# A change to a kernel

A Trainium2 kernel in Tile for eight cores. Each change is traced through the code before it is run; then its result is given, and at the end why.

## The inputs

From the reference program:

~~~python
kernel_name = 'mk_xattn_ffn_d1_seqx_r2_265ded'
~~~

The reference program's inputs, by name, type and shape, before any split over the cores:

~~~text
x: bfloat16 [2, 2048, 512]
ctx_768: bfloat16 [2, 77, 384]
L0_xattn_norm_g: bfloat16 [512]
L0_xattn_norm_b: bfloat16 [512]
L0_xattn_tnorm_g: bfloat16 [384]
L0_xattn_tnorm_b: bfloat16 [384]
L0_xattn_Wq: bfloat16 [512, 512]
L0_xattn_bq: bfloat16 [512]
L0_xattn_Wk: bfloat16 [384, 512]
L0_xattn_bk: bfloat16 [512]
L0_xattn_Wv: bfloat16 [384, 512]
L0_xattn_bv: bfloat16 [512]
L0_ffn_U1: bfloat16 [512, 128]
L0_ffn_V1: bfloat16 [128, 2048]
L0_ffn_b1: bfloat16 [2048]
L0_ffn_U2: bfloat16 [2048, 128]
L0_ffn_V2: bfloat16 [128, 512]
L0_ffn_b2: bfloat16 [512]
~~~

## The kernel

This version passes the check below.

~~~python
import ml_dtypes
import numpy as np
import concourse.bass as bass
from concourse import mybir
from concourse.libnrt import PhysicalAddress, get_dma_mask_from_physical, logical_to_physical_core_id
BF = mybir.dt.bfloat16
F32 = mybir.dt.float32
AX = mybir.AxisListType
ALU = mybir.AluOpType
AF = mybir.ActivationFunctionType
ENG = mybir.EngineType
H, HD, N, D, L = 16, 32, 77, 512, 384
HN = H * N
NCH = 10
EPS = 1e-5
PAIRS = 2
TOK = 256
def input_shard_spec():
    return {"x": ("core_a", ("core_b", "hbm"), None), "ctx_768": ("core_a", None, None)}
def _route(arm):
    rank = arm.logical % 8
    root = logical_to_physical_core_id((arm.logical - rank) % 128, arm.node_id_4 & 1, trn_type="TRN2")
    return rank, PhysicalAddress.from_phys(root), get_dma_mask_from_physical(arm.pa.phys % 128, root)
def _arrivals(arm):
    me = arm.pa.phys % 128
    n = 0
    for r in range(1, 8):
        src = logical_to_physical_core_id((arm.logical + r) % 128, arm.node_id_4 & 1, trn_type="TRN2")
        n += bin(get_dma_mask_from_physical(src, me)).count("1")
    return n
def _chunk_heads(c):
    h0 = (128 * c) // N
    h1 = min((128 * c + 127) // N, H - 1)
    return h0, h1 - h0 + 1
def _consts():
    ident = np.eye(128, dtype=np.float32)
    vmask = np.zeros((128, 30), np.float32)
    sel = np.zeros((128, NCH * 128), np.float32)
    for c in range(NCH):
        h0, nh = _chunk_heads(c)
        for p in range(128):
            col = 128 * c + p
            if col < HN:
                vmask[p, 3 * c + col // N - h0] = 1.0
                sel[col // N, col] = -1.0
    rep = np.zeros((128, 3 * N), np.float32)
    for n in range(3 * N):
        rep[n % N, n] = 1.0
    early = np.concatenate([ident, vmask], axis=1)
    late = np.concatenate([sel, rep, np.ones((128, 1), np.float32)], axis=1)[0:N]
    return early.astype(ml_dtypes.bfloat16), late.astype(ml_dtypes.bfloat16)
GSPAN = [(0, 3), (2, 5), (4, 8), (7, 10)]
KW = 564
SEG = [(0, 6), (6, 12), (12, 16)]
def kernel(tc, ins, outs):
    nc = tc.nc
    out = outs[0]
    x = ins["x"]
    ctx = ins["ctx_768"]
    w = {k.replace("L0_xattn_", "").replace("L0_ffn_", "f_"): v for k, v in ins.items()}
    of = out.rearrange("b (c i p) d -> p (b c) i d", p=128, i=4)
    early, late = _consts()
    cst_d = nc.inline_tensor(early, name="kconsts")
    lat_d = nc.inline_tensor(late, name="kconsts2")
    with (
        tc.sbuf_pool(name="const", bufs=1) as cp,
        tc.sbuf_pool(name="work", bufs=2) as wp,
        tc.sbuf_pool(name="small", bufs=6) as sp,
        tc.psum_pool(name="pa", bufs=2) as pa_,
        tc.psum_pool(name="pd", bufs=2) as pd_,
        tc.psum_pool(name="py", bufs=4) as py,
    ):
        class Alternate:
            n = 0
            both = True
            def tile(self, shape, dt, tag, name="pt"):
                p = (pa_, pd_)[self.n % 2] if self.both else pa_
                self.n += 1
                return p.tile(shape, dt, tag=tag, name=name)
        pp = Alternate()
        x_sb = [cp.tile([128, D], BF, name=f"x{i}") for i in range(4)]
        vec1 = cp.tile([18, 128], BF, name="vec1")
        vec2 = cp.tile([16, 128], BF, name="vec2")
        where = {"norm_g": (vec1, 0), "norm_b": (vec1, 4), "tnorm_g": (vec1, 8), "tnorm_b": (vec1, 11), "bq": (vec1, 14), "f_b1": (vec2, 0)}
        def load_vec(eng, nm):
            v, r = where[nm]
            n = w[nm].shape[0] // 128
            eng.dma_start(out=v[r:r + n, :], in_=w[nm].rearrange("(a b) -> a b", b=128))
        ctx_sb = cp.tile([N, L], BF, name="ctx")
        cst = cp.tile([128, 158], BF, name="cst")
        ident = cst[:, 0:128]
        vmask = cst[:, 128:158]
        wk = cp.tile([128, 3, D], BF, name="wk")
        wq = cp.tile([128, 4, D], BF, name="wq")
        wv = cp.tile([128, 3, D], BF, name="wv")
        sel = cp.tile([128, NCH * 128], BF, name="sel")
        rep = cp.tile([N, 3 * N + 1], BF, name="rep")
        bk = cp.tile([1, D], BF, name="bk")
        bv = cp.tile([1, D], BF, name="bv")
        u1 = cp.tile([128, 4, 128], BF, name="u1")
        v1 = cp.tile([128, 2048], BF, name="v1")
        u2 = cp.tile([128, 16, 128], BF, name="u2")
        v2 = cp.tile([128, D], BF, name="v2")
        b2 = cp.tile([128, D], BF, name="b2")
        zero = cp.tile([128, D], BF, name="zero")
        mhalf = cp.tile([128, 3], F32, name="mhalf")
        ones = cp.tile([1, 128], BF, name="ones")
        kz = cp.tile([128, 4 * KW], BF, name="kz")
        xnT = [cp.tile([128, 4, TOK], BF, name=f"xnT{j}") for j in range(PAIRS)]
        xh = [cp.tile([128, D], BF, name=f"xh{i}") for i in range(4)]
        qTs = [cp.tile([128, 4, TOK], BF, name=f"qT{j}") for j in range(PAIRS)]
        ch = cp.tile([N, L], BF, name="ch")
        vblk = cp.tile([128, 30, HD + 1], BF, name="vblk")
        cT = cp.tile([128, 3, N], BF, name="cT")
        vs = cp.tile([N, D], BF, name="vs")
        vcol1 = cp.tile([128, 18], F32, name="vcol1")
        vcol2 = cp.tile([128, 16], F32, name="vcol2")
        x1 = [cp.tile([128, D], BF, name=f"x1_{i}") for i in range(4)]
        xb = [cp.tile([128, D], F32, name=f"xb{i}") for i in range(4)]
        mT = [cp.tile([128, TOK], BF, name=f"mT{j}") for j in range(PAIRS)]
        eT = [cp.tile([128, NCH, TOK], BF, name=f"eT{j}") for j in range(PAIRS)]
        b1z = cp.tile([128, 2048], BF, name="b1z")
        onesq = cp.tile([128, 128], BF, name="onesq")
        u1c = cp.tile([128, 4, 128], BF, name="u1c")
        mean = cp.tile([128, 128], BF, name="mean")
        x1T = [cp.tile([128, 4, 128], BF, name=f"x1T{i}") for i in range(4)]
        pr = [cp.tile([128, 128], BF, name=f"pr{i}") for i in range(4)]
        pT = [cp.tile([128, 128], BF, name=f"pT{i}") for i in range(4)]
        gT = [cp.tile([128, 16, 128], BF, name=f"g{i}") for i in range(4)]
        qF = [cp.tile([128, 128], BF, name=f"qF{i}") for i in range(4)]
        obuf = [cp.tile([128, D], BF, name=f"o{i}") for i in range(4)]
        recv = [cp.tile([128, 8, D], BF, name=f"recv{i}") for i in range(4)]
        def col(nm, k):
            v, r = where[nm]
            return (vcol1 if v is vec1 else vcol2)[:, r + k:r + k + 1]
        def loads():
            sy, ac, po = nc.sync, nc.scalar, nc.gpsimd
            def xl(eng, i):
                eng.dma_start(out=x_sb[i][:], in_=x[0, i * 128:(i + 1) * 128, :])
            xl(sy, 0)
            ac.dma_start(out=ctx_sb[:], in_=ctx[0])
            xl(sy, 1)
            ac.dma_start(out=cst[:], in_=cst_d[:, :])
            load_vec(sy, "norm_g")
            load_vec(sy, "norm_b")
            load_vec(ac, "tnorm_g")
            load_vec(ac, "tnorm_b")
            load_vec(po, "bq")
            po.dma_start(out=bk[:], in_=w["bk"].rearrange("(o d) -> o d", o=1))
            po.dma_start(out=wk[:], in_=w["Wk"].rearrange("(k p) d -> p k d", p=128))
            sy.dma_start(out=wq[:], in_=w["Wq"].rearrange("(k p) d -> p k d", p=128))
            xl(sy, 2)
            xl(sy, 3)
            load_vec(sy, "f_b1")
            sy.dma_start(out=wv[:], in_=w["Wv"].rearrange("(k p) d -> p k d", p=128))
            sy.dma_start(out=bv[:], in_=w["bv"].rearrange("(o d) -> o d", o=1))
            sy.dma_start(out=sel[0:H, :], in_=lat_d[0:H, 0:NCH * 128])
            sy.dma_start(out=rep[:], in_=lat_d[:, NCH * 128:NCH * 128 + 3 * N + 1])
            sy.dma_start(out=u1[:], in_=w["f_U1"].rearrange("(k p) r -> p k r", p=128))
            sy.dma_start(out=v1[:], in_=w["f_V1"][:, :])
            sy.dma_start(out=b2[:], in_=w["f_b2"][:].partition_broadcast(128))
            sy.dma_start(out=u2[:], in_=w["f_U2"].rearrange("(k p) r -> p k r", p=128))
            sy.dma_start(out=v2[:], in_=w["f_V2"][:, :])
        def setup():
            nc.vector.memset(zero[:], 0.0)
            nc.vector.memset(mhalf[:], -0.5)
            nc.vector.memset(ones[:], 1.0)
            nc.vector.memset(mean[:], -1.0 / D)
            nc.vector.memset(sel[:], 0.0)
            nc.vector.memset(kz[:], 0.0)
        def gelu_table():
            nc.scalar.activation(dummy[:], mhalf[:, 0:1], AF.Gelu_apprx_tanh)
        dummy = cp.tile([128, 1], F32, name="dummy")
        def setup2():
            nc.scalar.activation(dummy[:], mhalf[:, 0:1], AF.Exp)
            busy(10)
        def busy(n):
            wu = pp.tile([128, D], F32, tag="a", name="wu")
            for r in range(n):
                nc.tensor.matmul(wu[:], lhsT=zero[:, 0:128], rhs=zero[:], start=True, stop=True)
        def ln_stats(srcs, p, ab):
            n = len(srcs)
            st = sp.tile([128, 3, 6], F32, tag="st", name="st")
            mv = sp.tile([128, 3, 2], F32, tag="mv", name="mv")
            ve = sp.tile([128, 3], F32, tag="ve", name="ve")
            rs = sp.tile([128, 3], F32, tag="rs", name="rs")
            for i, src in enumerate(srcs):
                nc.vector.bn_stats(out=st[:p[i], i, :], in_=src)
            for i in range(n):
                nc.vector.bn_aggr(out=mv[:p[i], i, :], in_=st[:p[i], i, :])
            nc.vector.tensor_scalar(ve[:p[0], 0:n], mv[:p[0], 0:n, 1], ab[0], ab[1], op0=ALU.mult, op1=ALU.add)
            nc.gpsimd.tensor_tensor(rs[:p[0], 0:n], ve[:p[0], 0:n], mhalf[:p[0], 0:n], op=ALU.pow)
            return [(mv[:p[i], i, 0:1], rs[:p[i], i:i + 1]) for i in range(n)]
        def ln_apply(dst, src, mr, eng=None):
            mu, rs = mr
            (eng or nc.vector).tensor_scalar(dst, src, mu, rs, op0=ALU.subtract, op1=ALU.mult)
        XAB = (1.0 + EPS, EPS * EPS)
        def vectors1():
            vps = pp.tile([128, 1024], BF, tag="a")
            nc.tensor.transpose(vps[:, 0:18], vec1[:], ident[0:18, 0:18])
            nc.vector.tensor_copy(vcol1[:], vps[:, 0:18])
        def vectors2():
            vps = pp.tile([128, 1024], BF, tag="a")
            nc.tensor.transpose(vps[:, 0:16], vec2[:], ident[0:16, 0:16])
            nc.vector.tensor_copy(vcol2[:], vps[:, 0:16])
        def xT(j, act):
            for kk in range(2):
                ps = py.tile([128, 4, TOK], BF, tag="y", name="xps")
                for t in range(2):
                    for k in range(2):
                        nc.tensor.transpose(ps[:, k, t * 128:(t + 1) * 128], xh[2 * j + t][:, (2 * kk + k) * 128:(2 * kk + k + 1) * 128], ident)
                for k in range(2 * kk, 2 * kk + 2):
                    if kk in act:
                        nc.scalar.activation(xnT[j][:, k, :], ps[:, k % 2, :], AF.Identity, bias=col("norm_b", k), scale=col("norm_g", k))
                    else:
                        nc.vector.tensor_scalar(xnT[j][:, k, :], ps[:, k % 2, :], col("norm_g", k), col("norm_b", k), op0=ALU.mult, op1=ALU.add)
        def q_proj(j, g):
            ps = py.tile([128, TOK], F32, tag="y", name="qps")
            for k in range(4):
                nc.tensor.matmul(ps[:], lhsT=wq[:, k, g * 128:(g + 1) * 128], rhs=xnT[j][:, k, :], start=(k == 0), stop=(k == 3))
            nc.scalar.activation(qTs[j][:, g, :], ps[:], AF.Identity, bias=col("bq", g), scale=1.0)
        def ctx_T():
            cps = pp.tile([128, 8, 128], BF, tag="a")
            for k in range(3):
                nc.tensor.transpose(cps[:, k, 0:N], ch[:, k * 128:(k + 1) * 128], ident[0:N, 0:N])
            for k in range(3):
                nc.vector.tensor_scalar(cT[:, k, :], cps[:, k, 0:N], col("tnorm_g", k), col("tnorm_b", k), op0=ALU.mult, op1=ALU.add)
        def k_proj():
            kv = kz[:].rearrange("p (g c) -> p g c", c=KW)
            for gg in range(2):
                kps = py.tile([128, 4, 128], F32, tag="y", name="kps")
                for g in range(2):
                    nc.tensor.matmul(kps[:, g, 0:N], lhsT=bk[:, (2 * gg + g) * 128:(2 * gg + g + 1) * 128], rhs=ones[:, 0:N], start=(g == 0), stop=False, skip_group_check=True)
                for g in range(2):
                    for k in range(3):
                        nc.tensor.matmul(kps[:, g, 0:N], lhsT=wk[:, k, (2 * gg + g) * 128:(2 * gg + g + 1) * 128], rhs=cT[:, k, :], start=False, stop=(k == 2), skip_group_check=True)
                for h in range(4):
                    dst = kv[HD * h:HD * h + HD, 2 * gg:2 * gg + 2, N * h:N * h + N]
                    nc.scalar.copy(dst, kps[HD * h:HD * h + HD, 0:2, 0:N])
        def v_proj():
            vp = py.tile([128, D], F32, tag="y", name="vp")
            for k in range(3):
                nc.tensor.matmul(vp[0:N], lhsT=cT[:, k, :], rhs=wv[:, k, :], start=(k == 0), stop=False)
            nc.tensor.matmul(vp[0:N], lhsT=ones[:, 0:N], rhs=bv[:], start=False, stop=True)
            nc.scalar.copy(vs[:], vp[0:N])
        def v_blocks(half):
            ns = 15 - half
            rp = py.tile([128, D], F32, tag="y", name="rp")
            for q in range(5):
                c = 5 * half + q
                h0, _ = _chunk_heads(c)
                nh = min(3, H - h0)
                s = (128 * c) % N
                nc.tensor.matmul(rp[:, 96 * q:96 * q + 32 * nh], lhsT=rep[:, s:s + 128], rhs=vs[:, 32 * h0:32 * (h0 + nh)], start=True, stop=True)
            nc.vector.tensor_tensor(
                vblk[:, 15 * half:15 * half + ns, 0:HD], rp[:, 0:32 * ns].rearrange("p (h d) -> p h d", d=HD),
                vmask[:, 15 * half:15 * half + ns].unsqueeze(2).broadcast_to([128, ns, HD]), op=ALU.mult)
        last_exp = [None]
        mxs = {}
        def s_seg(j, t, q):
            a, b = SEG[q]
            if q == 0:
                mxs[j, t] = sp.tile([128, H], BF, tag="mx", name="mx")
            ps = pp.tile([128, 512], F32, tag="a")
            h = a
            while h < b:
                e = min(b, (h // 4 + 1) * 4)
                g = h // 4
                o = KW * g - 4 * N * g
                nc.tensor.matmul(ps[:, (h - a) * N:(e - a) * N], lhsT=qTs[j][:, g, t * 128:(t + 1) * 128], rhs=kz[:, o + h * N:o + e * N], start=True, stop=True)
                h = e
            nc.vector.reduce_max(out=mxs[j, t][:, a:b], in_=ps[:, 0:(b - a) * N].rearrange("p (h n) -> p h n", n=N), axis=AX.X)
        def max_T(j):
            mp = pp.tile([H, 1024], BF, tag="a")
            for t in range(2):
                nc.tensor.transpose(mp[:, t * 128:(t + 1) * 128], mxs[j, t][:], ident)
            nc.vector.tensor_copy(mT[j][0:H, :], mp[:, 0:TOK])
        def scores_exp(j, c0):
            ps = pp.tile([128, 2, TOK], F32, tag="a")
            for c in (c0, c0 + 1):
                o = ps[:, c - c0]
                first = True
                for g in range(4):
                    a, b = GSPAN[g]
                    if a <= c < b:
                        s = 512 * g + (c - 2 * g) * 128
                        nc.tensor.matmul(o, lhsT=kz[:, s:s + 128], rhs=qTs[j][:, g, :], start=first, stop=False)
                        first = False
                nc.tensor.matmul(o, lhsT=sel[:, c * 128:(c + 1) * 128], rhs=mT[j][:], start=False, stop=True)
            last_exp[0] = nc.scalar.activation(eT[j][:, c0:c0 + 2, :], ps[:], AF.Exp, scale=float(1.0 / np.sqrt(HD)))
        yps = {}
        def pv(i):
            j, t = i // 2, i % 2
            yp = yps[i] = [py.tile([128, 8, HD + 1], F32, tag="y", name=f"yp{hf}") for hf in range(2)]
            started = [False, False]
            for c in range(NCH):
                h0, nh = _chunk_heads(c)
                for hf in range(2):
                    a, b = max(h0, 8 * hf), min(h0 + nh, 8 * hf + 8)
                    if a >= b:
                        continue
                    last = (c == NCH - 1) if hf else (b == 8 and (128 * (c + 1) >= 8 * N))
                    nc.tensor.matmul(
                        yp[hf][:, a - 8 * hf:b - 8 * hf, :].rearrange("p h d -> p (h d)"),
                        lhsT=eT[j][:, c, t * 128:(t + 1) * 128],
                        rhs=vblk[:, 3 * c + a - h0:3 * c + b - h0, :].rearrange("p h d -> p (h d)"),
                        start=not started[hf], stop=last, skip_group_check=True)
                    started[hf] = True
        def recip(i):
            ri = sp.tile([128, H], F32, tag="ri", name="ri")
            for hf in range(2):
                nc.vector.reciprocal(out=ri[:, 8 * hf:8 * hf + 8].unsqueeze(2), in_=yps[i][hf][:, :, HD:HD + 1])
            return ri, wp.tile([128, H, HD], BF, tag="ys", name="ys")
        def scale(i, hf, ry):
            ri, ys = ry
            nc.vector.tensor_tensor(ys[:, 8 * hf:8 * hf + 8, :], yps[i][hf][:, :, 0:HD], ri[:, 8 * hf:8 * hf + 8].unsqueeze(2).broadcast_to([128, 8, HD]), op=ALU.mult)
        def resid(i, ry):
            (nc.gpsimd if i > 1 else nc.vector).tensor_tensor(x1[i][:], ry[1][:].rearrange("p h d -> p (h d)"), x_sb[i][:], op=ALU.add)
        def residual_bias(i):
            nc.gpsimd.tensor_tensor(xb[i][:], x1[i][:], b2[:], op=ALU.add)
        class Stats:
            def __init__(self, src):
                self.src = src
                self.st = sp.tile([128, 6], F32, tag="st1", name="st1")
                self.mv = sp.tile([128, 2], F32, tag="mv1", name="mv1")
                self.ve = sp.tile([128, 1], F32, tag="ve1", name="ve1")
                self.rs = sp.tile([128, 1], F32, tag="rs1", name="rs1")
            def bn(self):
                nc.vector.bn_stats(out=self.st[:], in_=self.src)
            def aggr(self):
                nc.vector.bn_aggr(out=self.mv[:], in_=self.st[:])
            def rstd(self):
                nc.vector.tensor_scalar(self.ve[:], self.mv[:, 1:2], 1.0, EPS, op0=ALU.mult, op1=ALU.add)
                nc.gpsimd.tensor_tensor(self.rs[:], self.ve[:], mhalf[:, 0:1], op=ALU.pow)
        hps = {}
        def center_u1():
            ps = pp.tile([128, 128], F32, tag="a", name="cps1")
            for k in range(4):
                nc.tensor.matmul(ps[:], lhsT=mean[:], rhs=u1[:, k, :], start=(k == 0), stop=(k == 3))
            nc.vector.tensor_tensor(u1c[:], u1[:], ps[:].unsqueeze(1).broadcast_to([128, 4, 128]), op=ALU.add)
        def x1_T(i, eng):
            ps = py.tile([128, 8, 128], BF, tag="y", name="hps")
            for k in range(4):
                nc.tensor.transpose(ps[:, k, :], x1[i][:, k * 128:(k + 1) * 128], ident)
            if eng is nc.scalar:
                nc.scalar.copy(x1T[i][:], ps[:, 0:4, :])
            else:
                nc.vector.tensor_copy(x1T[i][:], ps[:, 0:4, :])
        def p_mm(i, st):
            ps = py.tile([128, 128], F32, tag="y", name="pps")
            for k in range(4):
                nc.tensor.matmul(ps[:], lhsT=x1T[i][:, k, :], rhs=u1c[:, k, :], start=(k == 0), stop=(k == 3))
            nc.vector.tensor_scalar(pr[i][:], ps[:], st.rs[:], None, op0=ALU.mult)
        qps = {}
        def p_T(i):
            ps = py.tile([128, 1024], BF, tag="y", name="pTp")
            nc.tensor.transpose(ps[:, 0:128], pr[i][:], ident)
            nc.vector.tensor_copy(pT[i][:], ps[:, 0:128])
        hd = []
        def hidden_banks():
            for d in range(2):
                hd.append(pd_.tile([128, 4, 128], F32, tag="a", name=f"hd{d}"))
                nc.tensor.matmul(hd[d][:].rearrange("p a b -> p (a b)"), lhsT=zero[:, 0:128], rhs=zero[:], start=True, stop=True)
        def seed(q):
            nc.vector.tensor_copy(hd[q // 2][:], vcol2[:, 4 * q:4 * q + 4].unsqueeze(2).broadcast_to([128, 4, 128]))
        def v1_gelu(i, q, mode):
            hp = hd[q // 2] if mode == "D" else pp.tile([128, 4, 128], F32, tag="a", name="hp")
            for f in range(4 * q, 4 * q + 4):
                nc.tensor.matmul(hp[:, f % 4, :], lhsT=v1[:, f * 128:(f + 1) * 128], rhs=pT[i][:], start=(mode != "D"), stop=(mode != "T"), skip_group_check=(mode == "D"))
                if mode == "T":
                    nc.tensor.matmul(hp[:, f % 4, :], lhsT=b1z[:, f * 128:(f + 1) * 128], rhs=onesq[:], start=False, stop=True)
            if mode != "A":
                nc.scalar.activation(gT[i][:, 4 * q:4 * q + 4, :], hp[:], AF.Gelu_apprx_tanh)
            else:
                for f in range(4 * q, 4 * q + 4):
                    nc.scalar.activation(gT[i][:, f, :], hp[:, f % 4, :], AF.Gelu_apprx_tanh, bias=col("f_b1", f), scale=1.0)
        def u2_mm(i, q):
            if q == 0:
                qps[i] = py.tile([128, 128], F32, tag="y", name="qp")
            for f in range(4 * q, 4 * q + 4):
                nc.tensor.matmul(qps[i][:], lhsT=u2[:, f, :], rhs=gT[i][:, f, :], start=(f == 0), stop=(f == 15))
        def q_copy(i):
            nc.vector.tensor_copy(qF[i][:], qps[i][:])
        def v2_out(i):
            op = py.tile([128, D], F32, tag="y", name="op")
            nc.tensor.matmul(op[:], lhsT=qF[i][:], rhs=v2[:], start=True, stop=True)
            nc.vector.tensor_tensor(obuf[i][:], op[:], xb[i][:], op=ALU.add)
        with tc.collective(replica_groups=[list(range(8))], shared_outs=[r[:] for r in recv], sems=4) as cc:
            def send(i):
                for arm in tc.SwitchCoreId([ENG.Pool, ENG.SP], n=256):
                    rank, pa, mask = _route(arm)
                    if rank != 0:
                        cc.remote_dma(recv[i][:, rank, :], obuf[i][:], remote_sem=cc.sems[i], pid=pa.pnc, routing_id=pa.rid, dma_engine_mask=mask)
                    else:
                        if i == 0:
                            cc.wait_entry_barrier(synchronizes=[r[:] for r in recv])
                        cc.wait_inc(cc.sems[i], _arrivals(arm), acquire=[recv[i][:]])
                        nc.sync.dma_start(out=of[:, 0, i], in_=obuf[i][:])
                        nc.sync.dma_start(out=of[:, 1:8, i], in_=recv[i][:, 1:8])
            with tc.manual_schedule(engines={ENG.PE, ENG.Activation, ENG.DVE, ENG.Pool, ENG.SP}):
                setup()
                loads()
                setup2()
                n = ln_stats([x_sb[0][:], x_sb[1][:]], (128, 128), XAB)
                nk = ln_stats([ctx_sb[:]], (N,), (1.0, EPS))
                ln_apply(xh[0][:], x_sb[0][:], n[0])
                ln_apply(xh[1][:], x_sb[1][:], n[1])
                vectors1()
                ln_apply(ch[:], ctx_sb[:], nk[0])
                busy(2)
                xT(0, (0,))
                ctx_T()
                busy(3)
                q_proj(0, 0)
                q_proj(0, 1)
                n = ln_stats([x_sb[2][:], x_sb[3][:]], (128, 128), XAB)
                nc.gpsimd.tensor_copy(vblk[:, :, HD:HD + 1], vmask.unsqueeze(2))
                nc.gpsimd.memset(onesq[:], 1.0)
                nc.gpsimd.memset(b1z[:], 0.0)
                nc.gpsimd.dma_start(out=b1z[0:1, :], in_=w["f_b1"].rearrange("(o d) -> o d", o=1))
                for j in range(PAIRS):
                    nc.gpsimd.memset(mT[j][:], 0.0)
                k_proj()
                q_proj(0, 2)
                ln_apply(xh[2][:], x_sb[2][:], n[0])
                ln_apply(xh[3][:], x_sb[3][:], n[1])
                s_seg(0, 0, 0)
                q_proj(0, 3)
                xT(1, (0, 1))
                s_seg(0, 0, 1)
                s_seg(0, 0, 2)
                s_seg(0, 1, 0)
                s_seg(0, 1, 1)
                v_proj()
                s_seg(0, 1, 2)
                q_proj(1, 0)
                max_T(0)
                q_proj(1, 1)
                scores_exp(0, 0)
                q_proj(1, 2)
                v_blocks(0)
                v_blocks(1)
                q_proj(1, 3)
                center_u1()
                scores_exp(0, 2)
                s_seg(1, 0, 0)
                scores_exp(0, 4)
                s_seg(1, 0, 1)
                s_seg(1, 0, 2)
                scores_exp(0, 6)
                s_seg(1, 1, 0)
                s_seg(1, 1, 1)
                scores_exp(0, 8)
                s_seg(1, 1, 2)
                pv(0)
                pv(1)
                max_T(1)
                ra = recip(0)
                scale(0, 0, ra)
                scale(0, 1, ra)
                scores_exp(1, 0)
                rb = recip(1)
                resid(0, ra)
                sa = Stats(x1[0][:])
                scale(1, 0, rb)
                sa.bn()
                scale(1, 1, rb)
                sa.aggr()
                resid(1, rb)
                sa.rstd()
                scores_exp(1, 2)
                scores_exp(1, 4)
                x1_T(0, nc.scalar)
                sb = Stats(x1[1][:])
                sb.bn()
                scores_exp(1, 6)
                p_mm(0, sa)
                vectors2()
                sb.aggr()
                sb.rstd()
                scores_exp(1, 8)
                x1_T(1, nc.vector)
                gelu_table()
                p_T(0)
                pv(2)
                p_mm(1, sb)
                F = (("T", "A", "T", "A"), ("D", "A", "D", "A"), ("D", "A", "D", "A"), ("D", "T", "D", "T"))
                pp.both = False
                v1_gelu(0, 0, F[0][0])
                pv(3)
                v1_gelu(0, 1, F[0][1])
                hidden_banks()
                rc = recip(2)
                scale(2, 0, rc)
                scale(2, 1, rc)
                resid(2, rc)
                residual_bias(0)
                p_T(1)
                rd = recip(3)
                scale(3, 0, rd)
                scale(3, 1, rd)
                resid(3, rd)
                residual_bias(1)
                sc = Stats(x1[2][:])
                sc.bn()
                sc.aggr()
                sc.rstd()
                sd = Stats(x1[3][:])
                seq = [(i, q) for i in range(4) for q in range(4)]
                for n, (i, q) in enumerate(seq):
                    if n + 2 < 16:
                        i2, q2 = seq[n + 2]
                        v1_gelu(i2, q2, F[i2][q2])
                    u2_mm(i, q)
                    if q == 3:
                        q_copy(i)
                    if F[i][q] == "D" and i < 3:
                        seed(q)
                    if q == 0 and i > 0:
                        v2_out(i - 1)
                        send(i - 1)
                    if n == 0:
                        x1_T(2, nc.vector)
                        seed(0)
                        sd.bn()
                        sd.aggr()
                        sd.rstd()
                        residual_bias(2)
                        residual_bias(3)
                    if n == 1:
                        seed(2)
                    if n == 2:
                        p_mm(2, sc)
                    if n == 3:
                        x1_T(3, nc.vector)
                    if n == 4:
                        p_T(2)
                    if n == 6:
                        p_mm(3, sd)
                    if n == 8:
                        p_T(3)
                v2_out(3)
                send(3)
~~~

## The check

Each version is built for the chip and then run in the instruction-level simulator with its race detector on. The run must end, and the outputs must be finite and agree with the reference within bounds. A version can fail by a data race, a semaphore race, a deadlock, NaN or inf, wrong values, a read of memory that it has not written, or a refusal by the build. The simulator fills memory that was never written with NaN and refuses most reads of bytes that still belong to an earlier tile. Tile gives a tile its slot at its first write; tiles of one tag take their slots in the order in which the code first writes them, while other ready work may be reordered; a deadlock over slots is found when the kernel is built.

## Change 1, to the kernel above

~~~diff
--- before.py
+++ after.py
@@ -358,6 +358,7 @@
             nc.vector.tensor_copy(pT[i][:], ps[:, 0:128])
         hd = []
         def hidden_banks():
+            pp.both = False
             for d in range(2):
                 hd.append(pd_.tile([128, 4, 128], F32, tag="a", name=f"hd{d}"))
                 nc.tensor.matmul(hd[d][:].rearrange("p a b -> p (a b)"), lhsT=zero[:, 0:128], rhs=zero[:], start=True, stop=True)
@@ -482,14 +483,14 @@
                 x1_T(1, nc.vector)
                 gelu_table()
                 p_T(0)
+                F = (("D", "A", "T", "A"), ("T", "A", "D", "A"), ("D", "A", "D", "A"), ("D", "A", "D", "T"))
+                hidden_banks()
+                seed(0)
+                p_mm(1, sb)
                 pv(2)
-                p_mm(1, sb)
-                F = (("T", "A", "T", "A"), ("D", "A", "D", "A"), ("D", "A", "D", "A"), ("D", "T", "D", "T"))
-                pp.both = False
                 v1_gelu(0, 0, F[0][0])
                 pv(3)
                 v1_gelu(0, 1, F[0][1])
-                hidden_banks()
                 rc = recip(2)
                 scale(2, 0, rc)
                 scale(2, 1, rc)
@@ -511,17 +512,16 @@
                     if n + 2 < 16:
                         i2, q2 = seq[n + 2]
                         v1_gelu(i2, q2, F[i2][q2])
+                    if n == 4:
+                        p_T(2)
                     u2_mm(i, q)
                     if q == 3:
                         q_copy(i)
-                    if F[i][q] == "D" and i < 3:
-                        seed(q)
                     if q == 0 and i > 0:
                         v2_out(i - 1)
                         send(i - 1)
                     if n == 0:
                         x1_T(2, nc.vector)
-                        seed(0)
                         sd.bn()
                         sd.aggr()
                         sd.rstd()
@@ -531,13 +531,17 @@
                         seed(2)
                     if n == 2:
                         p_mm(2, sc)
-                    if n == 3:
                         x1_T(3, nc.vector)
                     if n == 4:
-                        p_T(2)
+                        p_mm(3, sd)
+                        seed(0)
                     if n == 6:
-                        p_mm(3, sd)
+                        seed(2)
+                    if n == 7:
+                        p_T(3)
                     if n == 8:
-                        p_T(3)
+                        seed(0)
+                    if n == 10:
+                        seed(2)
                 v2_out(3)
                 send(3)
~~~

### Trace

1. Hunks in order.
 - `hidden_banks()` now sets `pp.both = False` before taking two `pd_` tiles of tag "a".
 - The preamble swaps in a new `F`. It runs `hidden_banks()`, `seed(0)` and `p_mm(1, sb)` ahead of `pv(2)`, and drops the later `hidden_banks()`.
 - In the loop, `p_T(2)` goes ahead of `u2_mm` at n=4, the automatic `seed(q)` for mode "D" is removed, and `seed(0)` at n=0 is removed.
 - `x1_T(3)` moves from n=3 to n=2, `p_mm(3)` from n=6 to n=4, and `p_T(3)` from n=8 to n=7.
 - New seeds: 0 at n=4, 2 at n=6, 0 at n=8, 2 at n=10.
 - Touched: banks `hd[0]`, `hd[1]`, tags "a" and "y", and `pr`, `pT`, `x1T`. No semaphore line changes.

2. Does any pp tile still land in `pd_` after the two `hd` tiles take both of its slots? `hidden_banks` holds both `pd_` buffers until the last D use. After it, the only pp user is `v1_gelu`, through `pp.tile(...)` for modes A and T. `both` is already False there, so `p = ... else pa_`. Between `p_T(0)` and `hidden_banks()` nothing calls pp. No request for a third `pd_` slot exists.

3. Can `hd0` and `hd1` get their slots? Among the earlier `pd_` tiles are those of `s_seg`, `max_T(1)`, `scores_exp(1, ..)` and `vectors2`. Their readers are DVE reductions and copies, and ACT exponentials, all coded before `hidden_banks()`. The last, `scores_exp(1, 8)`, is read by an ACT instruction that sits before `gelu_table()` and waits only on earlier PE work. The PE matmul into `hd` waits and then goes on.

4. Which D uses exist, and in which bank? `hd[q // 2]` gives bank 0 for q=0 and bank 1 for q=2. From the new `F`: (0,0) bank 0, (1,2) bank 1, (2,0) bank 0, (2,2) bank 1, (3,0) bank 0, (3,2) bank 1. There is no D at odd q, so no seed other than 0 and 2 is needed. `v1_gelu` at trip n handles seq[n+2]: (1,2) at n=4, (2,0) at n=6, (2,2) at n=8, (3,0) at n=10, (3,2) at n=12. (0,0) comes before the loop.

5. Is each D use preceded by exactly one fresh seed?
 - Bank 0: preamble `seed(0)` then (0,0); n=4 `seed(0)` then (2,0) at n=6; n=8 `seed(0)` then (3,0) at n=10.
 - Bank 1: n=1 `seed(2)` then (1,2) at n=4; n=6 `seed(2)` then (2,2) at n=8; n=10 `seed(2)` then (3,2) at n=12.
 - Each reseed comes after the previous use of its bank: (0,0) before n=4, (2,0) at n=6 before n=8, (1,2) at n=4 before n=6, (2,2) at n=8 before n=10.

 So the removed automatic seed leaves no D group on old sums. Values: `vcol2[:, 4*q:4*q+4]` gives columns 0..3 and 8..11, the f range of the same q.

6. Does a matmul with `start=False` really add to a DVE-written seed? The Trainium skill's PSUM page says engine writes neither set nor clear the written bits, and a matmul without the first flag adds only where the bit is set. `hidden_banks` writes each bank with `start=True` over 4×128 = 512 columns and 128 rows of output, so all bits of the bank are set. Later matmuls in that bank are D only, with `start=False`, so nothing clears them; A and T run in `pa_` banks. The preamble `seed(0)` follows the zero matmul in code on the same tile, so its overwrite comes second.

7. Does `seed(0)` have its source? `vectors2()` writes `vcol2` on DVE before `scores_exp(1, 8)`, well ahead of the new `seed(0)`. The move is past neither.

8. Are seed, matmul and gelu on one `hd` bank ordered between engines? DVE writes, PE adds, ACT reads, all through the same tile object, and Tile derives each wait from those accesses. The two `hd` tiles are separate banks, so `seed(2)` at n=6 beside (2,0) in bank 0 is no collision.

9. Could these waits close a circle? At n=4 DVE runs the `p_T(2)` copy, the `v2_out(0)` add, the `pr[3]` scaling, then `seed(0)`, which waits for the gelu of (0,0), long issued. At n=6 PE begins (2,0), waiting on that seed; DVE then waits in `seed(2)` for the gelu of (1,2), whose matmuls PE issued at n=4. At n=10 `seed(2)` waits on the gelu of (2,2) from n=8. Every wait points backward in code, so PE, DVE and ACT keep advancing. In the preamble, DVE goes `pT[0]` copy, `seed(0)`, `pr[1]`, `recip(2)`; PE goes `p_T(0)`, `hidden_banks`, `p_mm(1)`, `pv(2)`. No cross.

10. Tag "y" has four slots; who holds them?
 - Preamble order is `p_T(0)`, `p_mm(1)`, two of `pv(2)`, two of `pv(3)`, `p_T(1)`. The first two are freed by DVE copies coded before `recip(2)`, which lets `pv(3)` in. `p_T(1)` needs a `pv(2)` slot, freed by `scale(2, 0)` and `scale(2, 1)`, which wait only on `pv(2)` and on earlier DVE work.
 - Loop order is qps0, x1_T(2), p_mm(2), x1_T(3), p_T(2), qps1, op0, p_mm(3), p_T(3), qps2, op1, qps3, op2, op3.
 - The long holders are the qps tiles. p_T(2) may reuse qps0's slot, freed by `q_copy(0)` at n=3. qps2 at n=8 may reuse qps1's slot, freed by `q_copy(1)` at n=7. op3 may reuse qps2's, freed at n=11. Even strict rotation finds each release earlier in code.

11. Are moved reads still after their writers?
 - `p_T(2)` reads `pr[2]` from `p_mm(2)` at n=2, and (2,0) reads `pT[2]` at n=6.
 - `x1_T(3)` reads `x1[3]` from `resid(3)` before the loop.
 - `p_mm(3)` at n=4 reads `x1T[3]` from n=2 and `sd.rs` from n=0.
 - `p_T(3)` at n=7 reads `pr[3]` from n=4, and (3,0) reads `pT[3]` at n=10.
 - `p_mm(1, sb)` reads `x1T[1]` and `sb.rs`, both before it. `p_T(1)` still follows it.
 - (0,0) reads `pT[0]`, written just before.

12. Modes A and T at new places: (1,0) and (0,2) are T, (3,1) A, (3,3) T. T adds `b1z` right after its own `start=True` column group, before the next group's start clears the bank's bits, so no open group is hurt. `b1z` and `onesq` are filled by Pool long before. A takes its bias from `col("f_b1", f)`. Every quarter gets the bias once.

13. Weighing: no fault found. The riskiest access is the hand-placed reseed of `hd`, closed by `seed(0)` at n=4 and n=8 and `seed(2)` at n=1, n=6 and n=10, each between the last gelu and the next D use. The second risk is the early hold of both `pd_` slots, closed by `pp.both = False` inside `hidden_banks`. The forecast is that the version passes.

Verdict before the run: it passes the check (chance of passing: 93 in 100).

### Result

The version passed the check.

## Why change 1 passed

A near version deadlocked:

~~~text
concourse.bass_interp.DeadlockException: Deadlock detected!
Tile hp_671 (needed by I-672, InstMatmult from kernel.py::369) is waiting for a slot of tag 'a' of pool 'pd' (bufs=2); all of that tag's slots are held by hd0_629, hd1_631.
If the tiles on a line above must be live at the same time, raise bufs= for their tag or give some of them another tag.
Core 0, ins I-673, InstMatmult from kernel.py::369 deadlocked waiting for instruction I-672, InstMatmult from kernel.py::369 to start in instruction I-673
Core 0, ins I-674, InstMatmult from kernel.py::369 deadlocked waiting for instruction I-673, InstMatmult from kernel.py::369 to start in instruction I-674
[cut]
~~~

From that version to this one:

~~~diff
--- before.py
+++ after.py
@@ -359,4 +359,5 @@
         hd = []
         def hidden_banks():
+            pp.both = False
             for d in range(2):
                 hd.append(pd_.tile([128, 4, 128], F32, tag="a", name=f"hd{d}"))
~~~

The rule, from the message and the check's text: a tile that cannot get a slot of its tag waits until a holder is released. If that release lies behind the waiting instruction on the same queue, and `tc.manual_schedule` fixes that queue's order as it does here, the build finds a deadlock.

`hidden_banks()` takes both slots of `pd_` tag "a". The `hd` tiles keep them until the D uses at (3,0) for `hd[0]` and (3,2) for `hd[1]`. The A and T quarters also call `pp.tile(...)`, and while `both` is True `p = (pa_, pd_)[self.n % 2]` sends every second call to `pd_`.

The near version differs only by lacking `pp.both = False`. Its message shows the result: `hp_671`, needed by I-672, waits for a slot of pool 'pd' held by `hd0_629`, `hd1_631`, and I-673 and I-674 wait behind I-672. The last D matmuls, whose gelus would release those holders, come later in PE's code order. Which quarter `hp_671` is follows from a count: 31 `pp.tile` calls precede `v1_gelu(0, 1)`, so `self.n` is 31 there and that A quarter, the first `pp` call after `hidden_banks()`, goes to `pd_`.

With the line in `hidden_banks()`, every later `pp.tile` takes `else pa_`. The build then finds no cycle, and this version passed. The reseeds also stand: each D group has a fresh `seed` after the bank's previous gelu or, for the bank's first D group, after its zero matmul.

On a chip. No chip run of this version is shown, and a pass in the simulator leaves that open.

The trace in hindsight. The forecast was right, and step 2 decided it: it names the slots held by `hd`, which the near version's message confirms, and the `else pa_` branch, which the pass bears out.

Step 12 is false in "Modes A and T at new places: (1,0) and (0,2) are T, (3,1) A, (3,3) T". The old `F` already had T at (0,2) and (3,3); only (1,0), from D to T, and (3,1), from T to A, moved to A or T. Step 13 is false in "each between the last gelu and the next D use": `seed(2)` at n=1 has no earlier gelu on `hd[1]`, only the zero matmul. Step 3 is false where it places `max_T(1)` and `scores_exp(1, 8)` in `pd_`: with `pp.tile` calls counted from 0 they are calls 24 and 30, both in `pa_`. The last earlier `pd_` tile is that of `vectors2`, call 29, read by a DVE copy coded before `hidden_banks()`, so the conclusion of step 3 stands.

The slot order of steps 9 and 10 and the D, seed and tag "y" counts recount correctly, and the pass settles them for the simulator. No step rested on left-out lines.

To carry over. When a change takes all the buffers of a pool tag early and holds them, check that every later allocator call for that tag while they are held, including one through a helper that alternates pools, is switched away from that pool before its next tile, or raise `bufs=` for the tag or give some of the tiles another tag.
